# A change to a kernel

A Trainium2 kernel in raw Bass. Each change is traced through the code before it is run; then its result is given, and at the end why.

## The inputs

The reference program's inputs, by name, type and shape:

~~~text
L0_attn_x: float32 [1, 2048, 512]
L0_attn_Win: float32 [64, 512]
L0_attn_bin: float32 [64]
L0_attn_ln1_w: float32 [4, 64]
L0_attn_ln1_b: float32 [4, 64]
L0_attn_phz_re: float32 [4, 64]
L0_attn_phz_im: float32 [4, 64]
L0_attn_lc_re: float32 [4, 64]
L0_attn_lc_im: float32 [4, 64]
L0_attn_sc_lin: float32 [4, 64]
L0_attn_ln2_w: float32 [4, 64]
L0_attn_ln2_b: float32 [4, 64]
L0_attn_W1: float32 [4, 256, 64]
L0_attn_b1: float32 [4, 256]
L0_attn_W2: float32 [4, 64, 256]
L0_attn_b2: float32 [4, 64]
L0_attn_lnl_w: float32 [64]
L0_attn_lnl_b: float32 [64]
L0_attn_Wout: float32 [512, 64]
L0_attn_bout: float32 [512]
L0_ffn_codebook: float32 [8192, 8]
L0_ffn_idx_gate: int32 [1376, 64]
L0_ffn_idx_up: int32 [1376, 64]
L0_ffn_idx_down: int32 [512, 172]
~~~

## The kernel

This version passes the check below. Parts that the changes do not touch are left out, as marked.

~~~python
from contextlib import ExitStack
import numpy as np
import concourse.bass as bass
from concourse import mybir
F32 = mybir.dt.float32
F32R = mybir.dt.float32r
I32 = mybir.dt.int32
U16 = mybir.dt.uint16
ALU = mybir.AluOpType
ACT = mybir.ActivationFunctionType
P = 128
EPS = 1e-5
TINY = 1e-30
LN1_W, LN1_B, SC_LIN, LN2_W, LN2_B, B2, PHZ_RE, PHZ_IM, LC_RE, LC_IM, B1 = range(11)
PER_LAYER = 12
COS_C, SIN_C, DECAY, STATE0, B1P = 12, 13, 14, 15, 16
LAYER_COLS = 18
def build(nc, a, out):
    L, D = a["L0_attn_ln1_w"].shape
    T, V = a["L0_attn_x"].shape[1:]
    FF = a["L0_attn_W1"].shape[1]
    CB, CS = a["L0_ffn_codebook"].shape
    INNER = a["L0_ffn_idx_gate"].shape[0]
    C = 512
    NC = T // C
    NT = T // P
    TPC = C // P
    KT = V // P
    FK = FF // P
    FULL = INNER // P
    REST = INNER - FULL * P
    JG = V // CS
    JD = P // CS
    JH = JG // 2
    JP = JG + JH
    GROUPS = JP // JD
    QUADS = JP // 4
    TILES = FULL + 1
    PICKED = TILES - 1
    LOW = 512
    LT = LOW // P
    HIGH = CB // LOW
    SHARES = (6, 4)
    TURN_DOWN = (10, 5)
    FIRST_DOWN = 7
    EXTRA = 16
    JE = JP - EXTRA
    AHEAD = 4
    NL = L * PER_LAYER
    LNL_W, LNL_B, BIN, ROWS = NL, NL + 1, NL + 2, NL + 3
    x_in = a["L0_attn_x"][0].rearrange("(t p) v -> p t v", p=P)
    y_out = out[0].rearrange("(t p) v -> p t v", p=P)
    ctx = ExitStack()
    attn_ctx = ExitStack()
    parts = nc.dram_tensor("index_parts", (PICKED + 1, 2, JP, P), U16).ap()
    with ctx:
        def sb(name, shape, dt=F32, where=ctx):
            return where.enter_context(nc.sbuf_tensor(name, shape, dt))
        def sem(name):
            return ctx.enter_context(nc.semaphore(name))
        bank = [ctx.enter_context(nc.psum_tensor(f"bank{i}", [P, 512], F32)) for i in range(8)]
        x = sb("x", [P, NT, V])
        x1t_hi = sb("x1t_hi", [P, KT, T], F32R)
        ident = sb("ident", [P, P])
        stage_gate = [sb(f"stage_gate{b}", [P, V // 2]) for b in range(2)]
        stage_down = [sb(f"stage_down{b}", [P, KT, P]) for b in range(2)]
        idx_gate = [sb(f"idx_gate{b}", [P, JH], I32) for b in range(2)]
        idx_down = [sb(f"idx_down{b}", [P, KT, JD], I32) for b in range(2)]
        stage_more = sb("stage_more", [P, JE * CS])
        idx_more = sb("idx_more", [P, JE], I32)
        stats = sb("stats", [P, NT, 6])
        mv = sb("mv", [P, NT, 2])
        rstd = sb("rstd", [P, NT])
        shift = sb("shift", [P, NT])
        warm = sb("warm", [P, 1])
        eps = sb("eps", [P, 1])
        book = [sb(f"book{p}", [P, LT, CS * HIGH], F32R) for p in range(2)]
        adder = sb("adder", [P, 2 * P - CS], F32R)
        low_of = sb("low_of", [P, LT])
        high_of = sb("high_of", [P, 1])
        with attn_ctx:
            def at(name, shape, dt=F32):
                return sb(name, shape, dt, attn_ctx)
            sq = at("sq", [P, NC, C])
            rs = at("rs", [P, NC, C])
            xn = at("xn", [P, NC, C])
            g = at("g", [P, NC, C])
            h = at("h", [D, T])
            ff = at("ff", [P, NC, FK, C])
            hn = at("hn", [D + 1, T])
            woutt = at("woutt", [D + 1, V])
            book_in = at("book_in", [P, HIGH, LT, CS])
            adder_in = at("adder_in", [P, 2 * P - CS])
            iota_low = at("iota_low", [P, LT], I32)
            iota_m = at("iota_m", [P, 1], I32)
            parts_t = at("parts_t", [JP, PICKED + 1, 2, P], U16)
            rows = at("rows", [ROWS, P])
            cols = at("cols", [P, L, LAYER_COLS])
            last_cols = at("last_cols", [P, 3])
            lay = at("lay", [P, LAYER_COLS])
            tab = at("tab", [P, L, C])
            tab_l = at("tab_l", [P, C])
            cosp = at("cosp", [P, L, 10])
            sinp = at("sinp", [P, L, 10])
            small = at("small", [P, 12, L])
            sgn = at("sgn", [P, 1])
            perm = at("perm", [P, P])
            dup_ident = at("dup_ident", [P, D])
            centre = at("centre", [D, P])
            mean_p = at("mean_p", [P, P])
            mean_d = at("mean_d", [D, P])
            turn = at("turn", [P, P])
            turn_a = at("turn_a", [P, P])
            scale_add = at("scale_add", [P, D])
            w1_in = at("w1_in", [P, L * FK, D])
            w2_in = at("w2_in", [D, L, FF])
            win_in = at("win_in", [D, V])
            wout_in = at("wout_in", [P, KT, D])
            w1t_all = at("w1t_all", [D, L, FF])
            w2t_all = at("w2t_all", [P, L, FK, D])
            w1t = at("w1t", [D, FF])
            w2t = at("w2t", [P, FK, D])
            wint = at("wint", [P, KT, D])
            bout_row = at("bout_row", [1, V])
        xt, tabq, tmp = ff, g, xn
        high_f, low_f = (b[:, :, :].rearrange("p c n -> p (c n)")[:, 0:(PICKED + 1) * JP] for b in (sq, rs))
        high_i, low_i = (b[:, :, :].bitcast(I32).rearrange("p c n -> p (c n)")[:, 0:(PICKED + 1) * JP] for b in (sq, rs))
        picked_idx = high_i.rearrange("p (k j) -> p k j", k=PICKED + 1)
        x1t_lo = sb("x1t_lo", [P, KT, T], F32R)
        wg = [sb(f"wg{b}", [P, 2, KT, P], F32R) for b in range(2)]
        wu = [sb(f"wu{b}", [P, 2, KT, P], F32R) for b in range(2)]
        wd = [sb(f"wd{b}", [P, 2, V], F32R) for b in range(2)]
        prod = sb("prod", [P, 2, C])
        act_hi = sb("act_hi", [P, 2, T], F32R)
        act_lo = sb("act_lo", [P, 2, T], F32R)
        one_hot = [sb(f"one_hot{b}", [P, LT, 4 * P], F32R) for b in range(2)]
        chosen = [sb(f"chosen{b}", [P, 2, 4 * P], F32R) for b in range(2)]
        bc = [sb(f"bc{b}", [P, 2, 4 * P], U16) for b in range(4)]
        sem_names = """gate_index_in0 gate_index_in1 down_index_in0 down_index_in1 gate_in0 gate_in1 down_in0 down_in1
            x_in0 x_in1 x_in2 x_in3 rows_in w_in bout_in consts_made masks_made turned_w turned_x x_kept h_made bout_made
            cols_made phase_sqrt phase_tanh q_made mag_made link b1_sum b1_made tables_made layer_cols w_copied
            centred squared averaged rooted normed silu_made rotated scanned damped mixed h_mid normed2
            spread ff_made ff_back last_normed attn_out x_added aggregated rstd_made shift_made warmed x1_made x1_turned x1_hi x1_lo
            turned_stage w_hi w_lo gate_made up_made gate_silu product act_hi_made act_lo_made
            down_made down_added out_normed stored h_sum book_in idx_in idx_cleared idx_split parts_turned
            parts_kept parts_out bc_in0 bc_in1 bc_in2 bc_in3 one_hot_made candidates chosen_made more_in idx_more_in more_turned more_hi more_lo summed picked_kept iotas_made book_made w_kept eps_made means_made bout_sum
            stage_claimed spread_claimed rows_claimed lay_kept turn_begun turned_back stats_made""".split()
        s = {n: sem(n) for n in sem_names}
        ROW_DMAS = 10 + FK + 3
        def quads_before(n, slot):
            return slot if n is None else n * QUADS + slot + EXTRA // 4
        block = ctx.enter_context(nc.Block())
        @block.sync
        def _(sp):
            ig, iu = a["L0_ffn_idx_gate"], a["L0_ffn_idx_up"]
            idn = a["L0_ffn_idx_down"].rearrange("(q p) j -> p q j", p=P)
            last = FULL * P
            def gate_index(b, k, waited):
                if waited is not None:
                    sp.wait_ge(s[f"gate_in{b}"], waited * (16 * JH))
                    sp.sem_inc(s["rows_claimed"], 1)
                sp.dma_start(idx_gate[b][:, :], ig[bass.ds(k * P, P), JH:JG]).then_inc(s[f"gate_index_in{b}"], 16)
            def down_index(b, k, waited):
                if waited is not None:
                    sp.wait_ge(s[f"down_in{b}"], waited * (16 * KT * JD))
                    sp.sem_inc(s["rows_claimed"], 1)
                sp.dma_start(idx_down[b][:, :, :], idn[:, :, bass.ds(k * JD, JD)]).then_inc(s[f"down_index_in{b}"], 16)
            def spread_parts(n, slots):
                for slot in slots:
                    sp.wait_ge(s["chosen_made"], quads_before(n, slot) - 3)
                    sp.sem_inc(s["spread_claimed"], 1)
                    src = parts[bass.ds(n, 1), :, 4 * slot:4 * slot + 4, :].rearrange("o m j p -> o m (j p)").to_broadcast([P, 2, 4 * P])
                    sp.dma_start(bc[slot % 4][:, :, :], src).then_inc(s[f"bc_in{slot % 4}"], 16)
            sp.dma_start(idx_more[:, 0:JG], iu[0:P, :]).then_inc(s["idx_more_in"], 16)
            sp.dma_start(idx_more[:, JG:JE], ig[0:P, 0:JH - EXTRA]).then_inc(s["idx_more_in"], 16)
            per_layer = ["L0_attn_ln1_w", "L0_attn_ln1_b", "L0_attn_sc_lin", "L0_attn_ln2_w", "L0_attn_ln2_b", "L0_attn_b2",
                         "L0_attn_phz_re", "L0_attn_phz_im", "L0_attn_lc_re", "L0_attn_lc_im"]
            for n, name in enumerate(per_layer):
                sp.dma_start(rows[n:NL:PER_LAYER, :].rearrange("l (o d) -> l o d", o=2),
                             a[name].rearrange("l (o d) -> l o d", o=1).to_broadcast([L, 2, D])).then_inc(s["rows_in"], 16)
            for k in range(FK):
                sp.dma_start(rows[B1 + k:NL:PER_LAYER, :], a["L0_attn_b1"][:, k * P:(k + 1) * P]).then_inc(s["rows_in"], 16)
            for n, name in ((LNL_W, "L0_attn_lnl_w"), (LNL_B, "L0_attn_lnl_b"), (BIN, "L0_attn_bin")):
                sp.dma_start(rows[n:n + 1, :].rearrange("r (o d) -> r o d", o=2),
                             a[name].rearrange("(r o d) -> r o d", r=1, o=1).to_broadcast([1, 2, D])).then_inc(s["rows_in"], 16)
            sp.dma_start(picked_idx[:, 0:PICKED - 1, 0:JG], iu[P:last, :].rearrange("(k p) j -> p k j", p=P)).then_inc(s["idx_in"], 16)
            sp.dma_start(picked_idx[:, 0:PICKED - 1, JG:JP], ig[P:last, 0:JH].rearrange("(k p) j -> p k j", p=P)).then_inc(s["idx_in"], 16)
            for b in range(2):
                gate_index(b, b, None)
                down_index(b, b, None)
            sp.wait_ge(s["idx_cleared"], 2)
            sp.dma_start(picked_idx[:, PICKED, 0:EXTRA], ig[0:P, JH - EXTRA:JH]).then_inc(s["idx_in"], 16)
            sp.dma_start(picked_idx[0:REST, PICKED - 1, 0:JG], iu[last:INNER, :]).then_inc(s["idx_in"], 16)
            sp.dma_start(picked_idx[0:REST, PICKED - 1, JG:JP], ig[last:INNER, 0:JH]).then_inc(s["idx_in"], 16)
            for half in range(2):
                sp.dma_start(book_in[:, 8 * half:8 * half + 8, :, :],
                             a["L0_ffn_codebook"][half * CB // 2:(half + 1) * CB // 2, :].rearrange("(h k p) e -> p h k e", k=LT, p=P)
                             ).then_inc(s["book_in"], 16)
            for k in range(PICKED + 1):
                sp.wait_ge(s["parts_kept"], k + 1)
                sp.dma_start(parts[k].rearrange("m j p -> j m p"), parts_t[:, k, :, :]).then_inc(s["parts_out"], 16)
            sp.wait_ge(s["parts_out"], 16 * (PICKED + 1))
            sp.wait_ge(s["x1_lo"], NT)
            for slot in range(EXTRA // 4):
                src = parts[PICKED:PICKED + 1, :, 4 * slot:4 * slot + 4, :].rearrange("o m j p -> o m (j p)").to_broadcast([P, 2, 4 * P])
                sp.dma_start(bc[slot % 4][:, :, :], src).then_inc(s[f"bc_in{slot % 4}"], 16)
            with sp.Fori(0, FULL // 2 - 1) as i:
                for b in range(2):
                    turned = TURN_DOWN[b] + 5
                    spread_parts(2 * i + b, range(4))
                    gate_index(b, 2 * i + 2 + b, i + 1)
                    spread_parts(2 * i + b, range(4, turned))
                    down_index(b, 2 * i + 2 + b, i + 1)
                    spread_parts(2 * i + b, range(turned, QUADS))
            spread_parts(PICKED - 2, range(4))
            sp.wait_ge(s["gate_in0"], (FULL // 2) * (16 * JH))
            sp.dma_start(idx_gate[0][0:REST, :], ig[last:INNER, JH:JG]).then_inc(s["gate_index_in0"], 16)
            spread_parts(PICKED - 2, range(4, TURN_DOWN[0] + 5))
            sp.wait_ge(s["down_in0"], (FULL // 2) * (16 * KT * JD))
            sp.dma_start(idx_down[0][:, :, 0:REST // CS], idn[:, :, FULL * JD:]).then_inc(s["down_index_in0"], 16)
            spread_parts(PICKED - 2, range(TURN_DOWN[0] + 5, QUADS))
            spread_parts(PICKED - 1, range(QUADS))
            for t in range(NT):
                sp.wait_ge(s["out_normed"], t + 1)
                sp.dma_start(y_out[:, t, :], x[:, t, :]).then_inc(s["stored"], 16)
            sp.wait_ge(s["stored"], 16 * NT)
        @block.gpsimd
        def _(pool):
            pool.memset(ident[:, :], 0.0).then_inc(s["consts_made"], 1)
            pool.memset(perm[:, :], 0.0).then_inc(s["consts_made"], 1)
            pool.memset(dup_ident[:, :], 0.0).then_inc(s["consts_made"], 1)
            pool.wait_ge(s["consts_made"], 3)
            pool.affine_select(out=ident[:, :], in_=ident[:, :], compare_op=ALU.not_equal, fill=1.0, base=0,
                               pattern=[[-1, P]], channel_multiplier=1).then_inc(s["masks_made"], 1)
            for base, m in ((-D, perm), (D, perm), (0, dup_ident), (-D, dup_ident)):
                if base == D or (base == -D and m is dup_ident):
                    pool.wait_ge(s["masks_made"], 2 if m is perm else 4)
                pool.affine_select(out=m[:, :], in_=m[:, :], compare_op=ALU.not_equal, fill=1.0, base=base,
                                   pattern=[[-1, m.shape[1]]], channel_multiplier=1).then_inc(s["masks_made"], 1)
            pool.memset(adder_in[:, :], 0.0).then_inc(s["consts_made"], 1)
            pool.wait_ge(s["consts_made"], 4)
            block8 = adder_in[:, P - CS:P]
            pool.memset(block8, 1.0).then_inc(s["consts_made"], 1)
            pool.iota(iota_low[:, :], pattern=[[P, LT]], base=0, channel_multiplier=1).then_inc(s["iotas_made"], 1)
            pool.iota(iota_m[:, :], pattern=[[0, 1]], base=0, channel_multiplier=1).then_inc(s["iotas_made"], 1)
            pool.wait_ge(s["consts_made"], 5)
            pool.affine_select(out=block8, in_=block8, compare_op=ALU.is_ge, fill=0.0, base=0,
                               pattern=[[-HIGH, CS]], channel_multiplier=1).then_inc(s["masks_made"], 1)
            pool.wait_ge(s["masks_made"], 6)
            pool.affine_select(out=block8, in_=block8, compare_op=ALU.is_ge, fill=0.0, base=HIGH - 1,
                               pattern=[[HIGH, CS]], channel_multiplier=-1).then_inc(s["masks_made"], 1)
            def gather(dst, idx, sm):
                pool.indirect_dma_start(dst, None, a["L0_ffn_codebook"],
                                        bass.IndirectOffsetOnAxis(ap=idx, axis=0)).then_inc(sm, 16)
            def gather_gate(b, n):
                for j in range(JH):
                    gather(stage_gate[b][0:n, j * CS:(j + 1) * CS], idx_gate[b][0:n, j:j + 1], s[f"gate_in{b}"])
            def gather_down(b, jd):
                for q in range(KT):
                    for j in range(jd):
                        gather(stage_down[b][:, q, j * CS:(j + 1) * CS], idx_down[b][:, q, j:j + 1], s[f"down_in{b}"])
            def may_gather(index_in, arrived, turned):
                pool.wait_ge(s[index_in], arrived)
                pool.wait_ge(s["turned_stage"], turned)
                pool.sem_inc(s["stage_claimed"], 1)
            pool.wait_ge(s["idx_more_in"], 32)
            for j in range(JE):
                gather(stage_more[:, j * CS:(j + 1) * CS], idx_more[:, j:j + 1], s["more_in"])
            with pool.Fori(0, FULL // 2) as i:
                for b in range(2):
                    k = 2 * i + b
                    k = 2 * i + b
                    may_gather(f"gate_index_in{b}", i * 16 + 16, 2 * k - 3 + AHEAD)
                    gather_gate(b, P)
                    may_gather(f"down_index_in{b}", i * 16 + 16, 2 * k - 2 + AHEAD)
                    gather_down(b, JD)
            may_gather("gate_index_in0", (FULL // 2) * 16 + 16, 2 * FULL - 3 + AHEAD)
            gather_gate(0, REST)
            may_gather("down_index_in0", (FULL // 2) * 16 + 16, 2 * FULL - 2 + AHEAD)
            gather_down(0, REST // CS)
        @block.scalar
        def _(act):
            def load_x(c):
                act.dma_start(x[:, c * TPC:(c + 1) * TPC, :], x_in[:, c * TPC:(c + 1) * TPC, :]).then_inc(s[f"x_in{c}"], 16)
            load_x(0)
            act.dma_start(win_in[:, :], a["L0_attn_Win"]).then_inc(s["w_in"], 16)
            act.dma_start(w1_in[:, :, :], a["L0_attn_W1"].rearrange("l (k p) d -> p (l k) d", p=P)).then_inc(s["w_in"], 16)
            act.dma_start(w2_in[:, :, :], a["L0_attn_W2"].rearrange("l d f -> d l f")).then_inc(s["w_in"], 16)
            act.dma_start(wout_in[:, :, :], a["L0_attn_Wout"].rearrange("(k p) d -> p k d", p=P)).then_inc(s["w_in"], 16)
            act.dma_start(bout_row[:, :], a["L0_attn_bout"].rearrange("(o v) -> o v", o=1)).then_inc(s["bout_in"], 16)
            for c in range(1, NC):
                load_x(c)
            def keep_x(t):
                act.wait_ge(s["turned_x"], t + 1)
                c = t // TPC
                if c >= 2:
                    act.wait_ge(s["h_sum"], c - 1)
                act.activation(xt[:, c % 2 * 2:c % 2 * 2 + 2, :, (t % TPC) * P:(t % TPC + 1) * P],
                               bank[4 + t % 4][:, :].rearrange("p (a b n) -> p a b n", a=2, b=2), ACT.Copy).then_inc(s["x_kept"], 1)
            def keep_h(c):
                act.wait_ge(s["h_sum"], c + 1)
                act.activation(h[:, c * C:(c + 1) * C], bank[c][0:D, :], ACT.Identity, bias=last_cols[0:D, 2:3]).then_inc(s["h_made"], 1)
            for t in range(TPC):
                keep_x(t)
            act.wait_ge(s["q_made"], 1)
            act.activation(small[:, 8, :], small[:, 7, :], ACT.Sqrt).then_inc(s["phase_sqrt"], 1)
            for t in range(TPC, 2 * TPC):
                keep_x(t)
            act.wait_ge(s["mag_made"], 1)
            act.activation(cols[:, :, DECAY], small[:, 9, :], ACT.Tanh).then_inc(s["phase_tanh"], 1)
            act.wait_ge(s["cols_made"], 1)
            keep_h(0)
            for c in range(2, NC):
                for t in range(c * TPC, (c + 1) * TPC):
                    keep_x(t)
                keep_h(c - 1)
            keep_h(NC - 1)
            for k in range(PICKED + 1):
                act.wait_ge(s["parts_turned"], k + 1)
                act.activation(parts_t[:, k, :, :], bank[4 + k % 4][0:JP, 0:2 * P].rearrange("j (m p) -> j m p", m=2),
                               ACT.Copy).then_inc(s["parts_kept"], 1)
            def root(dst, src):
                return act.activation(dst, src, ACT.Abs_reciprocal_sqrt, bias=eps[0:dst.shape[0], :])
            def warm_root(n):
                act.wait_ge(s["warmed"], n + AHEAD)
                root(warm[:, :], eps[:, :]).then_inc(s["warmed"], 1)
            act.sem_inc(s["warmed"], AHEAD)
            act.wait_ge(s["eps_made"], 1)
            with act.Fori(0, L) as l:
                warm_root(2 * l)
                act.wait_ge(s["h_made"], l * NC + NC)
                act.wait_ge(s["w_kept"], 5)
                act.activation(w1t[:, :], w1t_all[:, bass.ds(l, 1), :].rearrange("d o f -> d (o f)"), ACT.Copy).then_inc(s["w_copied"], 1)
                act.activation(w2t[:, :, :].rearrange("p k d -> p (k d)"),
                               w2t_all[:, bass.ds(l, 1), :, :].rearrange("p o k d -> p (o k d)"), ACT.Copy).then_inc(s["w_copied"], 1)
                for c in range(NC):
                    act.wait_ge(s["centred"], l * 2 * NC + c + 1)
                    act.activation(sq[:, c, :], bank[c][:, :], ACT.Square).then_inc(s["squared"], 1)
                for c in range(NC):
                    act.wait_ge(s["averaged"], l * 2 * NC + c + 1)
                    root(rs[:, c, :], bank[4 + c][:, :]).then_inc(s["rooted"], 1)
                act.wait_ge(s["layer_cols"], l + 1)
                for c in range(NC):
                    act.wait_ge(s["normed"], l * NC + c + 1)
                    act.activation(sq[:, c, :], xn[:, c, :], ACT.Silu, bias=lay[:, LN1_B:LN1_B + 1],
                                   scale=lay[:, LN1_W:LN1_W + 1]).then_inc(s["silu_made"], 1)
                warm_root(2 * l + 1)
                for c in range(NC):
                    act.wait_ge(s["centred"], l * 2 * NC + NC + c + 1)
                    act.activation(sq[0:D, c, :], bank[4 + c][0:D, :], ACT.Square).then_inc(s["squared"], 1)
                for c in range(NC):
                    act.wait_ge(s["averaged"], l * 2 * NC + NC + c + 1)
                    root(rs[0:D, c, :], bank[c][0:D, :]).then_inc(s["rooted"], 1)
                for c in range(NC):
                    act.wait_ge(s["spread"], l * NC + c + 1)
                    for k in range(FK):
                        last = act.activation(ff[:, c, k, :], bank[4 * k + c][:, :], ACT.Silu, bias=lay[:, B1P + k:B1P + k + 1])
                    last.then_inc(s["ff_made"], 1)
            for c in range(NC):
                act.wait_ge(s["centred"], L * 2 * NC + c + 1)
                act.activation(sq[0:D, c, :], bank[c][0:D, :], ACT.Square).then_inc(s["squared"], 1)
            for c in range(NC):
                act.wait_ge(s["averaged"], L * 2 * NC + c + 1)
                root(rs[0:D, c, :], bank[4 + c][0:D, :]).then_inc(s["rooted"], 1)
            def keep_x1(t):
                act.wait_ge(s["x1_turned"], t + 1)
                act.activation(x1t_hi[:, :, t * P:(t + 1) * P], bank[4 + t % 4][:, :].rearrange("p (k n) -> p k n", k=KT),
                               ACT.Copy).then_inc(s["x1_hi"], 1)
            def normalize(t, shifted, signal):
                act.wait_ge(s["shift_made"], shifted)
                act.activation(x[:, t, :], x[:, t, :], ACT.Identity, bias=shift[:, t:t + 1], scale=rstd[:, t:t + 1]).then_inc(s[signal], 1)
            for t in range(NT + 2):
                if t < NT:
                    act.wait_ge(s["aggregated"], t + 1)
                    root(rstd[:, t:t + 1], mv[:, t, 1:2]).then_inc(s["rstd_made"], 1)
                if 1 <= t <= NT:
                    normalize(t - 1, t, "x1_made")
                if t >= 2:
                    keep_x1(t - 2)
            def keep_picked(b, n, g):
                act.wait_ge(s["summed"], quads_before(n, 4 * g + 4))
                w, q = (wu[b], g) if g < KT else (wg[b], g - KT)
                act.activation(w[:, :, q, :], bank[3][:, 0:2 * P].rearrange("p (m n) -> p m n", m=2), ACT.Copy).then_inc(s["picked_kept"], 1)
            def gate_hi(b, k, n):
                act.wait_ge(s["turned_stage"], 2 * k + 1 + AHEAD)
                act.activation(wg[b][:, 0, 2:KT, 0:n], bank[0][:, 0:2 * P].rearrange("p (k n) -> p k n", k=2)[:, :, 0:n],
                               ACT.Copy).then_inc(s["w_hi"], 1)
            def down_hi(b, k, n):
                act.wait_ge(s["turned_stage"], 2 * k + 2 + AHEAD)
                act.activation(wd[b][0:n, 0, :], bank[2][0:n, :], ACT.Copy).then_inc(s["w_hi"], 1)
            def silu(b, k, n, c):
                act.wait_ge(s["gate_made"], NC * k + c + 1)
                act.wait_ge(s["act_lo_made"], NC * k + c - 1 + AHEAD)
                act.activation(prod[0:n, c % 2, :], bank[0][0:n, :], ACT.Silu).then_inc(s["gate_silu"], 1)
            def product_hi(b, k, n, c):
                act.wait_ge(s["product"], NC * k + c + 1 + AHEAD)
                act.activation(act_hi[0:n, b, c * C:(c + 1) * C], prod[0:n, c % 2, :], ACT.Copy).then_inc(s["act_hi_made"], 1)
            act.sem_inc(s["picked_kept"], AHEAD - 1)
            act.sem_inc(s["gate_silu"], AHEAD)
            act.wait_ge(s["more_turned"], 1)
            act.activation(wu[0][:, 0, :, :], bank[1][:, :].rearrange("p (k n) -> p k n", k=KT), ACT.Copy).then_inc(s["more_hi"], 1)
            act.wait_ge(s["more_turned"], 2)
            act.activation(wg[0][:, 0, 0, :], bank[2][:, 0:P], ACT.Copy).then_inc(s["more_hi"], 1)
            act.wait_ge(s["summed"], EXTRA // 4)
            act.activation(wg[0][:, :, 1, :], bank[3][:, 0:2 * P].rearrange("p (m n) -> p m n", m=2), ACT.Copy).then_inc(s["picked_kept"], 1)
            with act.Fori(0, FULL // 2) as i:
                for b in range(2):
                    k = 2 * i + b
                    gate_hi(b, k, P)
                    for slot in range(QUADS):
                        if slot % 4 == 0 and slot:
                            keep_picked(1 - b, k, slot // 4 - 1)
                        c, share = divmod(slot, SHARES[b])
                        if c < NC and share == SHARES[b] // 2:
                            silu(b, k, P, c)
                        if 1 <= c <= NC and share == 1:
                            product_hi(b, k, P, c - 1)
                        if slot == TURN_DOWN[b]:
                            down_hi(b, k, P)
                    keep_picked(1 - b, k, GROUPS - 1)
                    if NC * SHARES[b] == QUADS:
                        product_hi(b, k, P, NC - 1)
            def out_roots(c):
                act.wait_ge(s["aggregated"], NT + (c + 1) * TPC)
                tiles = slice(c * TPC, (c + 1) * TPC)
                root(rstd[:, tiles], mv[:, tiles, 1:2].rearrange("p t o -> p (t o)")).then_inc(s["rstd_made"], 1)
            gate_hi(0, FULL, REST)
            for c in range(NC):
                silu(0, FULL, REST, c)
                product_hi(0, FULL, REST, c)
                if c == 0:
                    down_hi(0, FULL, REST)
                if c == NC - 2:
                    out_roots(0)
            for c in range(NC):
                if c:
                    out_roots(c)
                for t in range(c * TPC, (c + 1) * TPC):
                    normalize(t, NT + c + 1, "out_normed")
        @block.tensor
        def _(pe):
            def mm(dst, lhs, rhs, start=True, stop=True):
                return pe.matmul(dst, lhs, rhs, start=start, stop=stop)
            pe.sem_inc(s["turned_stage"], AHEAD)
            pe.wait_ge(s["masks_made"], 1)
            pe.wait_ge(s["rows_in"], 16 * ROW_DMAS)
            pe.transpose(bank[0][:, 0:ROWS], rows[:, :], ident[0:ROWS, 0:ROWS]).then_inc(s["turned_w"], 1)
            def turn_x(t):
                if t % TPC == 0:
                    pe.wait_ge(s[f"x_in{t // TPC}"], 16)
                if t >= 4:
                    pe.wait_ge(s["x_kept"], t - 3)
                for k in range(KT):
                    last = pe.transpose(bank[4 + t % 4][:, k * P:(k + 1) * P], x[:, t, k * P:(k + 1) * P], ident[:, :])
                last.then_inc(s["turned_x"], 1)
            def h_in(c):
                pe.wait_ge(s["x_kept"], (c + 1) * TPC)
                if c == 0:
                    pe.wait_ge(s["w_kept"], 5)
                    pe.wait_ge(s["b1_made"], 1)
                for k in range(KT):
                    last = mm(bank[c][0:D, :], wint[:, k, :], xt[:, c % 2 * 2 + k // 2, k % 2, :], k == 0, k == KT - 1)
                last.then_inc(s["h_sum"], 1)
            for t in range(TPC):
                turn_x(t)
            pe.wait_ge(s["w_in"], 64)
            for half in range(2):
                for n in range(4):
                    m = half * 4 + n
                    last = pe.transpose(bank[1 + half][0:D, n * P:(n + 1) * P], w1_in[:, m, :], ident[:, :])
                last.then_inc(s["turned_w"], 1)
            for m in range(L * FK):
                last = pe.transpose(bank[3][:, m * D:(m + 1) * D], w2_in[:, m // FK, (m % FK) * P:(m % FK + 1) * P], ident[0:D, 0:D])
            last.then_inc(s["turned_w"], 1)
            pe.wait_ge(s["w_kept"], 2)
            for k in range(KT):
                last = pe.transpose(bank[1][:, k * D:(k + 1) * D], win_in[:, k * P:(k + 1) * P], ident[0:D, 0:D])
            last.then_inc(s["turned_w"], 1)
            for k in range(KT):
                last = pe.transpose(bank[2][0:D, k * P:(k + 1) * P], wout_in[:, k, :], ident[:, :])
            last.then_inc(s["turned_w"], 1)
            for t in range(TPC, 2 * TPC):
                turn_x(t)
            pe.wait_ge(s["cols_made"], 1)
            pe.wait_ge(s["w_kept"], 5)
            for m in range(L * FK):
                last = mm(bank[0][:, m:m + 1], w1t_all[:, m // FK, (m % FK) * P:(m % FK + 1) * P], cols[0:D, m // FK, LN2_B:LN2_B + 1])
            last.then_inc(s["b1_sum"], 1)
            mm(bank[3][0:1, :], last_cols[0:D, 1:2], woutt[0:D, :]).then_inc(s["bout_sum"], 1)
            h_in(0)
            for c in range(2, NC):
                for t in range(c * TPC, (c + 1) * TPC):
# ... lines 493 to 508 left out
            with pe.Fori(0, L) as l:
# ... lines 510 to 529 left out
                for c in range(NC):
                    pe.wait_ge(s["normed2"], l * NC + c + 1)
                    for k in range(FK):
                        last = mm(bank[4 * k + c][:, :], w1t[:, k * P:(k + 1) * P], g[0:D, c, :])
                    last.then_inc(s["spread"], 1)
                for c in range(NC):
                    pe.wait_ge(s["ff_made"], l * NC + c + 1)
                    for k in range(FK):
                        last = mm(bank[c][0:D, :], w2t[:, k, :], ff[:, c, k, :], k == 0, k == FK - 1)
                    last.then_inc(s["ff_back"], 1)
            for c in range(NC):
                pe.wait_ge(s["h_made"], L * NC + c + 1)
# ... lines 542 to 545 left out
            def turn_x1(t):
                pe.wait_ge(s["x1_made"], t + 1)
                if t >= 4:
                    pe.wait_ge(s["x1_lo"], t - 3)
                for k in range(KT):
                    last = pe.transpose(bank[4 + t % 4][:, k * P:(k + 1) * P], x[:, t, k * P:(k + 1) * P], ident[:, :])
                last.then_inc(s["x1_turned"], 1)
            pe.wait_ge(s["last_normed"], NC)
            for t in range(NT + 3):
                if t < NT:
                    if t >= 4:
                        pe.wait_ge(s["x_added"], t - 3)
                    mm(bank[t % 4][:, :], hn[:, t * P:(t + 1) * P], woutt[:, :]).then_inc(s["attn_out"], 1)
                if t >= 3:
                    turn_x1(t - 3)
            def exact3(dst, w, v, start, stop):
                mm(dst, w[0], v[0], start, False)
                mm(dst, w[0], v[1], False, False)
                return mm(dst, w[1], v[0], False, stop)
            def candidates(n, slot):
                done = quads_before(n, slot)
                pe.wait_ge(s["one_hot_made"], done + 1)
                if n is not None or slot >= 2:
                    pe.wait_ge(s["chosen_made"], done - 1)
                for m in range(2):
                    for q in range(LT):
                        last = mm(bank[4 + 2 * (slot % 2) + m][:, :], book[m][:, q, :], one_hot[slot % 2][:, q, :], q == 0, q == LT - 1)
                last.then_inc(s["candidates"], 1)
            def add_up(n, slot):
                pe.wait_ge(s["chosen_made"], quads_before(n, slot) + 1)
                if n is not None and slot % 4 == 0:
                    pe.wait_ge(s["picked_kept"], n * GROUPS + slot // 4 + AHEAD)
                for jj in range(4):
                    j = slot % 4 * 4 + jj
                    last = mm(bank[3][:, 0:2 * P].rearrange("p (m n) -> p m n", m=2), adder[:, P - CS - CS * j:2 * P - CS - CS * j],
                              chosen[slot % 2][:, :, jj * P:(jj + 1) * P], j == 0, j == JD - 1)
                last.then_inc(s["summed"], 1)
            def turn_gate(b, i, k, n):
                pe.wait_ge(s["gate_silu"], NC * k + AHEAD)
                pe.wait_ge(s[f"gate_in{b}"], i * (16 * JH) + 16 * JH)
                for q in range(2):
                    last = pe.transpose(bank[0][:, q * P:q * P + n], stage_gate[b][0:n, q * P:(q + 1) * P], ident[0:n, 0:n])
                last.then_inc(s["turned_stage"], 1)
            def turn_down(b, i, n):
                if b == 0:
                    pe.wait_ge(s["down_added"], NT * i + AHEAD)
                pe.wait_ge(s[f"down_in{b}"], i * (16 * KT * JD) + 16 * KT * (n // CS))
                for q in range(KT):
                    last = pe.transpose(bank[2][0:n, q * P:(q + 1) * P], stage_down[b][:, q, 0:n], ident[:, :])
                last.then_inc(s["turned_stage"], 1)
            def hidden(b, k, n, c, share, shares):
                tok = slice(c * C, (c + 1) * C)
                count = 2 * KT * 3
                for m in range(share * count // shares, (share + 1) * count // shares):
# ... lines 600 to 602 left out
                    if m == 0 and c == 0:
                        pe.wait_ge(s["picked_kept"], k * GROUPS + AHEAD)
                        pe.wait_ge(s["w_hi"], 2 * k + 1)
                        pe.wait_ge(s["w_lo"], 2 * k + 1)
                    if first:
                        pe.wait_ge(s[read], NC * k + c + AHEAD)
                    done = mm(bank[dst][0:n, :], w[:, part // 2, q, 0:n], (x1t_hi, x1t_lo, x1t_hi)[part][:, q, tok], first, last)
                    if last:
                        done.then_inc(s[made], 1)
            def down(i, k, n, tiles, t, banks):
# ... lines 613 to 615 left out
                if t % TPC == 0:
                    pe.wait_ge(s["act_hi_made"], NC * k + t // TPC + 1)
                    pe.wait_ge(s["act_lo_made"], NC * k + t // TPC + 1 + AHEAD)
                if t >= len(banks):
                    pe.wait_ge(s["down_added"], NT * i + t + 1 - len(banks) + AHEAD)
                tok = slice(t * P, (t + 1) * P)
                for b in range(tiles):
                    last = exact3(bank[banks[t % len(banks)]][:, :], (act_hi[0:n, b, tok], act_lo[0:n, b, tok]),
                                  (wd[b][0:n, 0, :], wd[b][0:n, 1, :]), b == 0, b == tiles - 1)
                last.then_inc(s["down_made"], 1)
            pe.wait_ge(s["x1_hi"], NT)
            pe.wait_ge(s["x1_lo"], NT)
            pe.wait_ge(s["more_in"], 16 * JE)
            for dst, first, count in ((1, 0, KT), (2, KT, 1)):
# ... lines 630 to 666 left out
        def _(v):
            chained = [0]
            def link(ins):
                chained[0] += 1
                ins.then_inc(s["link"], 1)
                v.wait_ge(s["link"], chained[0])
            def tt(o, x0, x1, op):
                return v.tensor_tensor(o, x0, x1, op)
            v.sem_inc(s["act_lo_made"], AHEAD)
            v.sem_inc(s["product"], AHEAD)
            v.sem_inc(s["down_added"], AHEAD)
            v.memset(picked_idx[REST:P, PICKED - 1, :], 0).then_inc(s["idx_cleared"], 1)
            v.memset(picked_idx[:, PICKED, EXTRA:JP], 0).then_inc(s["idx_cleared"], 1)
            v.memset(eps[:, :], EPS).then_inc(s["eps_made"], 1)
            v.memset(mean_p[:, :], 1.0 / P).then_inc(s["means_made"], 1)
            v.memset(mean_d[:, :], 1.0 / D).then_inc(s["means_made"], 1)
# ... lines 683 to 697 left out
            S = [small[:, n, :] for n in range(12)]
# ... lines 699 to 731 left out
            def unit(k, x0, y0):
                tt(S[0], x0, x0, ALU.mult)
                link(tt(S[1], y0, y0, ALU.mult))
                link(tt(S[4], S[0], S[1], ALU.add))
                link(v.tensor_scalar(S[0], S[4], -0.5, 1.5, ALU.mult, ALU.add))
                tt(cosp[:, :, k], x0, S[0], ALU.mult)
                link(tt(sinp[:, :, k], y0, S[0], ALU.mult))
# ... lines 739 to 774 left out
            with v.Fori(0, L) as l:
# ... lines 776 to 806 left out
                for c in range(NC):
                    v.wait_ge(s["ff_back"], l * NC + c + 1)
                    hc = h[:, c * C:(c + 1) * C]
                    v.scalar_tensor_tensor(hc, bank[c][0:D, :], lay[0:D, B2:B2 + 1], hc, ALU.add, ALU.add).then_inc(s["h_made"], 1)
# ... lines 811 to 821 left out
            for c in range(NC):
                v.wait_ge(s["rooted"], L * 2 * NC + c + 1)
                v.scalar_tensor_tensor(hn[0:D, c * C:(c + 1) * C], bank[c][0:D, :], last_cols[0:D, 0:1], rs[0:D, c, :],
                                       ALU.mult, ALU.mult).then_inc(s["last_normed"], 1)
            def measure(t, n):
                v.bn_stats(stats[:, t, :], x[:, t, :]).then_inc(s["stats_made"], 1)
                v.wait_ge(s["stats_made"], n + 1)
                v.bn_aggr(mv[:, t, :], stats[:, t, :]).then_inc(s["aggregated"], 1)
            def make_shift(first, n, roots):
                v.wait_ge(s["rstd_made"], roots)
                tiles = slice(first, first + n)
                v.scalar_tensor_tensor(shift[:, tiles], mv[:, tiles, 0:1].rearrange("p t o -> p (t o)"), -1.0, rstd[:, tiles],
                                       ALU.mult, ALU.mult).then_inc(s["shift_made"], 1)
            def keep_lo(t):
                v.wait_ge(s["x1_hi"], t + 1)
                tt(x1t_lo[:, :, t * P:(t + 1) * P], bank[4 + t % 4][:, :].rearrange("p (k n) -> p k n", k=KT),
                   x1t_hi[:, :, t * P:(t + 1) * P].bitcast(F32), ALU.subtract).then_inc(s["x1_lo"], 1)
            for t in range(NT + 4):
                if t < NT:
                    v.wait_ge(s["attn_out"], t + 1)
                    tt(x[:, t, :], x[:, t, :], bank[t % 4][:, :], ALU.add).then_inc(s["x_added"], 1)
                    v.wait_ge(s["x_added"], t + 1)
                    measure(t, t)
                if 1 <= t <= NT:
# ... lines 846 to 848 left out
            def one_hots(n, slot):
                v.wait_ge(s[f"bc_in{slot % 4}"], 16 if n is None else n * (16 * QUADS // 4) + 16 * (slot // 4) + 32)
                if n is not None or slot >= 2:
                    v.wait_ge(s["candidates"], quads_before(n, slot) - 1)
                for q in range(LT):
                    last = v.tensor_scalar(one_hot[slot % 2][:, q, :], bc[slot % 4][:, 0, :], low_of[:, q:q + 1], None,
                                           ALU.is_equal)
                last.then_inc(s["one_hot_made"], 1)
            def choose(n, slot):
                v.wait_ge(s["candidates"], quads_before(n, slot) + 1)
                if n is not None or slot >= 2:
                    v.wait_ge(s["summed"], quads_before(n, slot) - 1)
                for m in range(2):
                    last = v.scalar_tensor_tensor(chosen[slot % 2][:, m, :], bc[slot % 4][:, 1, :], high_of[:, 0:1],
                                                  bank[4 + 2 * (slot % 2) + m][:, :], ALU.is_equal, ALU.mult)
                last.then_inc(s["chosen_made"], 1)
            def gate_lo(b, k, n):
                v.wait_ge(s["w_hi"], 2 * k + 1)
                tt(wg[b][:, 1, 2:KT, 0:n], bank[0][:, 0:2 * P].rearrange("p (k n) -> p k n", k=2)[:, :, 0:n],
                   wg[b][:, 0, 2:KT, 0:n].bitcast(F32), ALU.subtract).then_inc(s["w_lo"], 1)
            def down_lo(b, k, n):
                v.wait_ge(s["w_hi"], 2 * k + 2)
                tt(wd[b][0:n, 1, :], bank[2][0:n, :], wd[b][0:n, 0, :].bitcast(F32), ALU.subtract).then_inc(s["w_lo"], 1)
            def product(b, k, n, c):
                v.wait_ge(s["up_made"], NC * k + c + 1)
                v.wait_ge(s["gate_silu"], NC * k + c + 1 + AHEAD)
                pc = prod[0:n, c % 2, :]
                tt(pc, pc, bank[1][0:n, :], ALU.mult).then_inc(s["product"], 1)
            def product_lo(b, k, n, c):
                v.wait_ge(s["act_hi_made"], NC * k + c + 1)
                tok = slice(c * C, (c + 1) * C)
                tt(act_lo[0:n, b, tok], prod[0:n, c % 2, :], act_hi[0:n, b, tok].bitcast(F32), ALU.subtract).then_inc(s["act_lo_made"], 1)
            def add_down(i, t, banks):
                v.wait_ge(s["down_made"], NT * i + t + 1)
                tt(x[:, t, :], x[:, t, :], bank[banks[t % len(banks)]][:, :], ALU.add).then_inc(s["down_added"], 1)
# ... lines 884 to 917 left out
            for c in range(NC + 1):
# ... lines 919 to 923 left out
                else:
                    for t in range((c - 1) * TPC, c * TPC):
                        add_down(FULL // 2, t, (2, 4, 5, 6))
                        v.wait_ge(s["down_added"], NT * (FULL // 2) + t + 1 + AHEAD)
                        measure(t, NT + t)
                if c >= 2:
                    make_shift((c - 2) * TPC, TPC, NT + c - 1)
            make_shift((NC - 1) * TPC, TPC, NT + NC)
_INS = ["L0_attn_x", "L0_attn_Win", "L0_attn_bin", "L0_attn_ln1_w", "L0_attn_ln1_b", "L0_attn_phz_re", "L0_attn_phz_im",
# ... lines 933 to 935 left out
def kernel(**inputs):
# ... lines 937 to 940 left out
    for name in _INS:
        array = np.ascontiguousarray(inputs[name])
        arrays[f"in_{name}"] = array
        args[name] = nc.dram_tensor(f"in_{name}", array.shape, mybir.dt.from_np(array.dtype), kind="ExternalInput").ap()
    shape = inputs["L0_attn_x"].shape
    out = nc.dram_tensor("out_x", shape, F32, kind="ExternalOutput").ap()
# ... lines 947 to 950 left out
~~~

## The check

Each version is built for the chip and then run in the instruction-level simulator with its race detector on. The run must end, and the outputs must be finite and agree with the reference within bounds. A version can fail by a data race, a semaphore race, a deadlock, NaN or inf, wrong values, a read of memory that it has not written, or a refusal by the build. The simulator fills memory that was never written with NaN and refuses most reads of bytes that still belong to an earlier tile. The race detector takes semaphore waits and drains, with what follows from them, as order. Queue order serves between TensorE's matmuls and transposes, except in the row-tile case below; on another engine it does not order a compute instruction's write after an earlier compute instruction's read, whatever the distance. It also counts as data races, when nothing orders them, two engines on one PSUM bank and 32-partition quadrant, reads included; two matmuls from different row tiles of one tiling mode into one bank and quadrant; and two Pool instructions in which different Q7 cores both read or both write the same 16 partitions, the cores being counted from each operand's start partition. A wait on an engine's compute instruction covers its earlier compute instructions. Most reads of SBUF or PSUM bytes last written under another tensor's name are refused, padding included.

## Change 1, to the kernel above

~~~diff
--- before.py
+++ after.py
@@ -72,7 +72,6 @@
         mv = sb("mv", [P, NT, 2])
         rstd = sb("rstd", [P, NT])
         shift = sb("shift", [P, NT])
-        warm = sb("warm", [P, 1])
         eps = sb("eps", [P, 1])
         book = [sb(f"book{p}", [P, LT, CS * HIGH], F32R) for p in range(2)]
         adder = sb("adder", [P, 2 * P - CS], F32R)
@@ -140,7 +139,7 @@
             x_in0 x_in1 x_in2 x_in3 rows_in w_in bout_in consts_made masks_made turned_w turned_x x_kept h_made bout_made
             cols_made phase_sqrt phase_tanh q_made mag_made link b1_sum b1_made tables_made layer_cols w_copied
             centred squared averaged rooted normed silu_made rotated scanned damped mixed h_mid normed2
-            spread ff_made ff_back last_normed attn_out x_added aggregated rstd_made shift_made warmed x1_made x1_turned x1_hi x1_lo
+            spread ff_made ff_back last_normed attn_out x_added aggregated rstd_made shift_made x1_made x1_turned x1_hi x1_lo
             turned_stage w_hi w_lo gate_made up_made gate_silu product act_hi_made act_lo_made
             down_made down_added out_normed stored h_sum book_in idx_in idx_cleared idx_split parts_turned
             parts_kept parts_out bc_in0 bc_in1 bc_in2 bc_in3 one_hot_made candidates chosen_made more_in idx_more_in more_turned more_hi more_lo summed picked_kept iotas_made book_made w_kept eps_made means_made bout_sum
@@ -288,6 +287,7 @@
             act.dma_start(w2_in[:, :, :], a["L0_attn_W2"].rearrange("l d f -> d l f")).then_inc(s["w_in"], 16)
             act.dma_start(wout_in[:, :, :], a["L0_attn_Wout"].rearrange("(k p) d -> p k d", p=P)).then_inc(s["w_in"], 16)
             act.dma_start(bout_row[:, :], a["L0_attn_bout"].rearrange("(o v) -> o v", o=1)).then_inc(s["bout_in"], 16)
+            act.wait_ge(s["rows_in"], 16 * ROW_DMAS)
             for c in range(1, NC):
                 load_x(c)
             def keep_x(t):
@@ -321,13 +321,8 @@
                                ACT.Copy).then_inc(s["parts_kept"], 1)
             def root(dst, src):
                 return act.activation(dst, src, ACT.Abs_reciprocal_sqrt, bias=eps[0:dst.shape[0], :])
-            def warm_root(n):
-                act.wait_ge(s["warmed"], n + AHEAD)
-                root(warm[:, :], eps[:, :]).then_inc(s["warmed"], 1)
-            act.sem_inc(s["warmed"], AHEAD)
             act.wait_ge(s["eps_made"], 1)
             with act.Fori(0, L) as l:
-                warm_root(2 * l)
                 act.wait_ge(s["h_made"], l * NC + NC)
                 act.wait_ge(s["w_kept"], 5)
                 act.activation(w1t[:, :], w1t_all[:, bass.ds(l, 1), :].rearrange("d o f -> d (o f)"), ACT.Copy).then_inc(s["w_copied"], 1)
@@ -344,7 +339,6 @@
                     act.wait_ge(s["normed"], l * NC + c + 1)
                     act.activation(sq[:, c, :], xn[:, c, :], ACT.Silu, bias=lay[:, LN1_B:LN1_B + 1],
                                    scale=lay[:, LN1_W:LN1_W + 1]).then_inc(s["silu_made"], 1)
-                warm_root(2 * l + 1)
                 for c in range(NC):
                     act.wait_ge(s["centred"], l * 2 * NC + NC + c + 1)
                     act.activation(sq[0:D, c, :], bank[4 + c][0:D, :], ACT.Square).then_inc(s["squared"], 1)
~~~

### Trace

1. Hunks in order.
   - a) `warm = sb("warm", [P, 1])` goes: one SBUF tensor, 4 bytes per partition.
   - b) `warmed` leaves `sem_names`.
   - c) ScalarE gains `act.wait_ge(s["rows_in"], 16 * ROW_DMAS)` between the `bout_row` load and `load_x(1)`.
   - d) `def warm_root`, `act.sem_inc(s["warmed"], AHEAD)` and the call `warm_root(2 * l)` go.
   - e) The call `warm_root(2 * l + 1)` goes, between the Silu loop and the second Square loop.

2. Names first. Does anything printed still use `warm` or `s["warmed"]`? The uses were the tensor line, the helper, the `sem_inc` and the two calls, all of them removed. The scalar block is printed whole, and `warm` was written only there. `eps` keeps its writer, `v.memset(eps[:, :], EPS)`, and `act.wait_ge(s["eps_made"], 1)` still stands before the loop, ahead of every `root`.

3. Layout. Tensors after `rstd` and `shift` may move down by one `[P, 1]` slot. The element types are 4 bytes or U16, and the shift is 4 bytes or a padded multiple of it, so element alignment holds. `attn_ctx` tensors and those that reuse its space, such as `x1t_lo`, move together. Space only shrinks.

4. The new wait: can it be met? `ROW_DMAS = 10 + FK + 3`, defined before the block. The sync engine issues 10 DMAs in the `per_layer` loop, FK for `b1` and 3 for the last names, each adding 16, so the final value is exactly 16 × (13 + FK). `PER_LAYER = 12` with `B1` at 10 gives FK = 2, so 15 DMAs and 240. Ahead of them sync issues only the two `idx_more` loads, with no wait. Nothing ScalarE does later is needed for those DMAs, so no cycle forms.

5. Is it a semaphore race? The DMAs share one semaphore, and intermediate counts would be ambiguous; the Trainium skill's DMA page says only the full count proves the data landed. The wait asks for the full total, which only all 15 completions reach, and TensorE already uses the same threshold before transposing `rows`. The wait clears nothing.

6. What does the delay hold up? `load_x(0)`, the four `w_in` loads and `bout_row` are issued before it. `x_in1` to `x_in3` come later. TensorE waits `x_in{t // TPC}` in `turn_x`, itself after its own `rows_in` wait. `keep_x(0)` waits `turned_x` 1, which needs `x_in0` alone. No consumer of `x` chunks 1 to 3 runs without its `x_in` wait in the printed code, so this costs time only.

7. The removed waits had a side effect: `warm_root(n)` waited `warmed >= n + 4`, that is, for warm root n-1 and hence all earlier ScalarE work. For l = 0, n = 0 was met by `sem_inc`; n = 1 covered everything before the loop; n = 2 covered layer 0 through its Silu loop. ScalarE queue order alone does not replace that. Which later ScalarE write relied on it?

8. `sq`: Square writes it, then Silu overwrites it after `normed >= l * NC + c + 1`. The second Square overwrites `sq[0:D]` after `centred >= l * 2 * NC + NC + c + 1`, which means the second centring, whose input is built from Silu's result through `silu_made`, the rotation and mixing. The vector and TensorE lines linking these are partly left out, but they must consume that Silu before `h` is made. The next layer's Square is behind `h_made`, whose printed producer follows `ff_back`.

9. `rs`: the second root waits `averaged`, downstream of `normed`, whose producer reads the first `rs`. `ff`: layer 1's Silu follows `spread`, reached after layer 0's `ff_back`, which waited `ff_made`. `w1t` and `w2t`: rewritten after `h_made >= l * NC + NC`; the printed add waits `ff_back`, issued after the matmuls that read both.

10. Pre-loop work: `parts_t` is not rewritten in the loop. `xt` shares `ff`; its last write signals `x_kept`, waited by `h_in`, then `h_sum`, `keep_h` and `h_made`. Banks 4 to 7 read by the `parts_t` copies are rewritten by averaging matmuls, ordered after `squared`, which covers earlier ScalarE instructions. ScalarE's `lay` reads end with Silu calls signalled by `ff_made`. No other engine ever waited on `warmed`.

11. Values: `warm` never fed a result. Function tables are loaded per activation need, so losing the pre-load changes cost only.

12. Weighing: the riskiest spot is the second Square into `sq`, closed by `act.wait_ge(s["centred"], l * 2 * NC + NC + c + 1)`; the added `rows_in` wait meets its exact total. Some uncertainty remains in the unseen loop lines. A pass is forecast.

Verdict before the run: it passes the check (chance of passing: 95 in 100).

### Result

The version passed the check.

## Why change 1 passed

A near version failed with a semaphore race:

~~~text
SemaphoreRace: Activation (I-1921) waits for semaphore $112 rows_in >= 112, which can be met by SP (I-54) (incremented it to 16), SP (I-55) (incremented it to 32), SP (I-56) (incremented it to 48), SP (I-57) (incremented it to 64), SP (I-58) (incremented it to 80), SP (I-59) (incremented it to 96), SP (I-60) (incremented it to 112) and also by SP (I-57) (incremented it to 64), SP (I-58) (incremented it to 80), SP (I-59) (incremented it to 96), SP (I-60) (incremented it to 112), SP (I-61) (incremented it to 128), SP (I-62) (incremented it to 144), SP (I-63) (incremented it to 160): on hardware the wait may pass after either.
~~~

From that version to this one (the hunks that bear on the fault; 4 others are left out):

~~~diff
--- before.py
+++ after.py
@@ -284,5 +283,4 @@
                 act.dma_start(x[:, c * TPC:(c + 1) * TPC, :], x_in[:, c * TPC:(c + 1) * TPC, :]).then_inc(s[f"x_in{c}"], 16)
             load_x(0)
-            act.wait_ge(s["rows_in"], 16 * (ROW_DMAS // 2))
             act.dma_start(win_in[:, :], a["L0_attn_Win"]).then_inc(s["w_in"], 16)
             act.dma_start(w1_in[:, :, :], a["L0_attn_W1"].rearrange("l (k p) d -> p (l k) d", p=P)).then_inc(s["w_in"], 16)
@@ -290,4 +288,5 @@
             act.dma_start(wout_in[:, :, :], a["L0_attn_Wout"].rearrange("(k p) d -> p k d", p=P)).then_inc(s["w_in"], 16)
             act.dma_start(bout_row[:, :], a["L0_attn_bout"].rearrange("(o v) -> o v", o=1)).then_inc(s["bout_in"], 16)
+            act.wait_ge(s["rows_in"], 16 * ROW_DMAS)
             for c in range(1, NC):
                 load_x(c)
~~~

The place most likely to break is the added wait on `rows_in`, which 15 separate DMAs raise by 16 each (`ROW_DMAS = 10 + FK + 3`; `B1` at 10 and `PER_LAYER = 12` leave FK = 2).

In the near version ScalarE waited for `16 * (ROW_DMAS // 2)` = 112. The message says that 112 can be met by SP I-54 to I-60 and also by I-57 to I-63, and that "on hardware the wait may pass after either". The DMA page of the Trainium skill agrees that completion is not FIFO per issuing engine, so a middle count names no particular DMAs.

This version waits for `16 * ROW_DMAS` = 240, the sum of every increment that the printed code gives `rows_in`. Only one set can reach it: all of them. It cannot hang, because sync issues those DMAs with no wait in front and needs nothing from ScalarE to do so.

Removing `warm_root` also removed ScalarE's waits on its own earlier work. The printed reuses stay ordered by waits such as `act.wait_ge(s["h_made"], l * NC + NC)` and the `centred` thresholds, whose links lie partly in left-out lines.

The trace in hindsight. The forecast was right. Step 5 decided it: the wait asks for the full total, so no other set of increments can meet it; step 4's 240 recounts, and the near version's 112 fits 15 // 2 = 7 DMAs.

Steps 8 to 10 rested partly on left-out vector and TensorE lines for the chains from `silu_made` to `centred`, from `normed` to `averaged`, and from `squared` to the averaging matmuls. The pass settles, for the simulator, that the `sq`, `rs` and bank reuse is ordered; that these chains are what orders it stays inferred. Steps 2 and 10 assumed that no unseen line uses `warm` or `warmed`; the successful build settles that. Step 3's shift size was a guess that did not matter.

To carry over. When a wait is added on a semaphore that several DMAs in flight share, check that its threshold is the full total of their increments, since a partial count can be met by different sets. When self-waits are removed, check each reused buffer for another wait that follows its earlier access.
